# Preamble reordering: a four-bank PSUM tensor for projection and gate, a new order of the weight-tile turns, and matching moves on the PE, ACT and DVE streams

A Trainium2 kernel in raw Bass, reviewed for correctness before it was run.

## The reference

~~~python
import numpy as np
import jax
import jax.numpy as jnp
def _softmax(x, axis=-1):
    return jax.nn.softmax(x, axis=axis)
def _gelu(x):
    return jax.nn.gelu(x, approximate=True)
def _silu(x):
    return jax.nn.silu(x)
def _sigmoid(x):
    return jax.nn.sigmoid(x)
def _layernorm(x, axis=-1, eps=1e-05):
    m = jnp.mean(x, axis=axis, keepdims=True)
    v = jnp.var(x, axis=axis, keepdims=True)
    return (x - m) / jnp.sqrt(v + eps)
def _scatter_add(tgt, idx, src, axis=0):
    return tgt.at[idx].add(src)
def _segment_sum(src, seg, n):
    return jax.ops.segment_sum(src, seg, n)
kernel_name = 'mk_cond_resid_d2_seqx_r4_0ec575'
def setup_inputs(seed: int=0):
    np.random.seed(seed)
    _w = jnp.asarray
    def _rec_inputs():
        import jax
        import jax.numpy as jnp
        _rk = jax.random.key(seed)
        x = -0.0003929 + 0.9999 * jax.random.normal(jax.random.fold_in(_rk, 1), (64, 64, 1024), jnp.float32)
        _lenS = 64 - jax.random.randint(jax.random.fold_in(_rk, 7), (64,), 0, max(1, 64 // 4) + 1, jnp.int32)
        _lenS2 = 64 - jax.random.randint(jax.random.fold_in(_rk, 8), (64,), 0, max(1, 64 // 4) + 1, jnp.int32)
        itok_B_8_3872 = jax.random.randint(jax.random.fold_in(_rk, 11), (64,), 8, 3873, jnp.int32)
        itok_B_0_7 = jax.random.randint(jax.random.fold_in(_rk, 12), (64,), 0, 8, jnp.int32)
        return (x, itok_B_8_3872, itok_B_0_7)
    x, itok_B_8_3872, itok_B_0_7 = _rec_inputs()
    def _L0_cond_setup():
        import math
        import jax, jax.numpy as jnp
        import numpy as np
        H, N, B, L = (64, 64, 16, 1024)
        DT_MIN, DT_MAX = (0.001, 0.1)
        def _get_kernel(log_dt, C, log_A_real, A_imag, length):
            Cc = C[..., 0] + 1j * C[..., 1]
            dt = jnp.exp(log_dt)
            A = -jnp.exp(log_A_real) + 1j * A_imag
            dtA = A * dt[:, None]
            P = dtA[:, :, None] * jnp.arange(length, dtype=jnp.float32)
            Cs = Cc * (jnp.exp(dtA) - 1.0) / A
            K = 2.0 * jnp.einsum('hn,hnl->hl', Cs, jnp.exp(P)).real
            return K
        key = jax.random.key(seed)
        ks = jax.random.split(key, 6)
        u = jax.random.normal(ks[0], (B, H, L), dtype=jnp.float32)
        length = jax.random.randint(ks[1], (B,), 0, L)
        log_dt = jax.random.uniform(ks[2], (H,), dtype=jnp.float32) * (math.log(DT_MAX) - math.log(DT_MIN)) + math.log(DT_MIN)
        C = jax.random.normal(ks[3], (H, N, 2), dtype=jnp.float32)
        log_A_real = jnp.log(0.5 * jnp.ones((H, N), dtype=jnp.float32))
        A_imag = math.pi * jnp.broadcast_to(jnp.arange(N, dtype=jnp.float32), (H, N))
        D = jax.random.normal(ks[4], (H,), dtype=jnp.float32)
        return {'u': u, 'length': length, 'log_dt': log_dt, 'C': C, 'log_A_real': log_A_real, 'A_imag': A_imag, 'D': D}
    _L0_cond_all = _L0_cond_setup()
    _L0_cond_in = {k: v for k, v in _L0_cond_all.items() if k in ('log_dt', 'C', 'log_A_real', 'A_imag', 'D')}
    del _L0_cond_all
    def _L1_cond_setup():
        import jax, jax.numpy as jnp
        import numpy as np
        TOP_K = 2
        LANG_BIAS = 5.0
        SCALING = 32.0 / 16.0
        LANGUAGE_PAD_ID = -1
        key = jax.random.key(seed)
        ks = jax.random.split(key, 6)
        B, T, D, O, E, R = (4, 512, 1024, 1024, 8, 16)
        x = jax.random.normal(ks[0], (B, T, D), dtype=jnp.float32)
        language_ids = jax.random.randint(ks[1], (B,), 0, E).astype(jnp.int64)
        W = jax.random.normal(ks[2], (O, D), dtype=jnp.float32) * (1.0 / np.sqrt(D))
        Wr = jax.random.normal(ks[3], (E, D), dtype=jnp.float32) * (1.0 / np.sqrt(D))
        A = jax.random.normal(ks[4], (E, R, D), dtype=jnp.float32) * (1.0 / np.sqrt(D))
        Bm = jax.random.normal(ks[5], (O, R), dtype=jnp.float32) * 0.0
        Bm = jnp.broadcast_to(Bm, (E, O, R)) + jax.random.normal(ks[5], (E, O, R), dtype=jnp.float32) * 0.02
        return {'x': x, 'language_ids': language_ids, 'W': W, 'Wr': Wr, 'A': A, 'B': Bm}
    _L1_cond_all = _L1_cond_setup()
    _L1_cond_in = {k: v for k, v in _L1_cond_all.items() if k in ('W', 'Wr', 'A', 'B')}
    del _L1_cond_all
    return {'x': x, 'itok_B_8_3872': itok_B_8_3872, 'itok_B_0_7': itok_B_0_7, 'L0_cond_log_dt': _L0_cond_in['log_dt'], 'L0_cond_C': _L0_cond_in['C'], 'L0_cond_log_A_real': _L0_cond_in['log_A_real'], 'L0_cond_A_imag': _L0_cond_in['A_imag'], 'L0_cond_D': _L0_cond_in['D'], 'L1_cond_W': _L1_cond_in['W'], 'L1_cond_Wr': _L1_cond_in['Wr'], 'L1_cond_A': _L1_cond_in['A'], 'L1_cond_B': _L1_cond_in['B']}
def reference(x, itok_B_8_3872, itok_B_0_7, L0_cond_log_dt, L0_cond_C, L0_cond_log_A_real, L0_cond_A_imag, L0_cond_D, L1_cond_W, L1_cond_Wr, L1_cond_A, L1_cond_B):
    import jax
    import jax.numpy as jnp
    def _L0_cond_ref(u, length, log_dt, C, log_A_real, A_imag, D):
        import math
        import jax, jax.numpy as jnp
        import numpy as np
        H, N, B, L = (64, 64, 16, 1024)
        DT_MIN, DT_MAX = (0.001, 0.1)
        def _get_kernel(log_dt, C, log_A_real, A_imag, length):
            Cc = C[..., 0] + 1j * C[..., 1]
            dt = jnp.exp(log_dt)
            A = -jnp.exp(log_A_real) + 1j * A_imag
            dtA = A * dt[:, None]
            P = dtA[:, :, None] * jnp.arange(length, dtype=jnp.float32)
            Cs = Cc * (jnp.exp(dtA) - 1.0) / A
            K = 2.0 * jnp.einsum('hn,hnl->hl', Cs, jnp.exp(P)).real
            return K
        Bq, Hq, Lq = u.shape
        mask = (jnp.arange(Lq) < length[:, None]).astype(u.dtype)
        u_m = u * mask[:, None, :]
        kernel = _get_kernel(log_dt, C, log_A_real, A_imag, Lq)
        n = 2 * Lq
        k_f = jnp.fft.rfft(kernel, n=n)
        u_f = jnp.fft.rfft(u_m, n=n)
        y = jnp.fft.irfft(u_f * k_f, n=n)[..., :Lq]
        y = y + u_m * D[:, None]
        return y * mask[:, None, :]
    def _L1_cond_ref(x, language_ids, W, Wr, A, B):
        import jax, jax.numpy as jnp
        import numpy as np
        TOP_K = 2
        LANG_BIAS = 5.0
        SCALING = 32.0 / 16.0
        LANGUAGE_PAD_ID = -1
        base = jnp.einsum('btd,od->bto', x, W)
        E = Wr.shape[0]
        logits = jnp.einsum('btd,ed->bte', x.astype(jnp.float32), Wr.astype(jnp.float32))
        expert_targets = language_ids
        valid = expert_targets >= 0
        tgt = jnp.where(valid, expert_targets, 0)
        bias = jax.nn.one_hot(tgt, E, dtype=logits.dtype) * LANG_BIAS
        bias = jnp.where(valid[:, None], bias, 0.0)
        logits = logits + bias[:, None, :]
        topw, topi = jax.lax.top_k(logits, TOP_K)
        weights = jax.nn.softmax(topw, axis=-1)
        gates = jnp.sum(jax.nn.one_hot(topi, E, dtype=weights.dtype) * weights[..., None], axis=-2)
        gates = gates.astype(x.dtype)
        h = jnp.einsum('btd,erd->bter', x, A)
        lora_out = jnp.einsum('bter,bte,eor->bto', h, gates, B)
        return base + SCALING * lora_out
    x = x + _L0_cond_ref(x, itok_B_8_3872, L0_cond_log_dt, L0_cond_C, L0_cond_log_A_real, L0_cond_A_imag, L0_cond_D)
    x = x + _L1_cond_ref(x, itok_B_0_7, L1_cond_W, L1_cond_Wr, L1_cond_A, L1_cond_B)
    return x
_drawn_inputs = setup_inputs
def setup_inputs(seed=0):
    import zlib
    import numpy as np
    out = dict(_drawn_inputs(seed))
    spreads = {'L0_cond_log_A_real': (-0.6931471824645996, 0.2)}
    factors = {}
    for name, (base, spread) in spreads.items():
        noise = np.random.default_rng([zlib.crc32(name.encode()), seed]).standard_normal(out[name].shape)
        drawn = base * np.exp(spread * noise) if base else spread * noise
        out[name] = jnp.asarray(drawn.astype(out[name].dtype))
    for name, factor in factors.items():
        out[name] = (out[name] * factor).astype(out[name].dtype)
    return out
~~~

## The kernel before

This version passed the check below.

Parts that the change does not touch are left out, as marked.

~~~python
import math
from contextlib import ExitStack
import concourse.bass as bass
from concourse import mybir
F32 = mybir.dt.float32
F32R = mybir.dt.float32r
I32 = mybir.dt.int32
U32 = mybir.dt.uint32
ALU = mybir.AluOpType
ACT = mybir.ActivationFunctionType
P = 128
SEQS, HEADS, LEN = 64, 64, 1024
MODES = 64
CH = LEN // P
PAIRS = HEADS // 2
LEAD = 2
EXPERTS, RANK = 8, 16
ER = EXPERTS * RANK
LANG_BIAS, SCALING = 5.0, 2.0
WCOLS = LEN + ER + EXPERTS
BANKS = [(0, 388), (388, 776), (776, WCOLS)]
GATE = BANKS[2]
H0 = LEN - GATE[0]
L0 = H0 + ER
KPITCH = LEN + P
NA, NB = 16, 64
POS = NB + NA
KG = 8
KGROUPS = HEADS // KG
MAGIC = 1.5 * 2.0 ** 23
LN2_HI, LN2_LO = 0.693359375, -2.12194440054690583e-4
TWO_PI = 6.283185
def cond_resid_kernel(nc, x, lengths, languages, log_dt, C, log_A_real, A_imag, D, W, Wr, A, B, out):
    kpad = nc.dram_tensor("kpad", (HEADS, KPITCH), F32, kind="Internal").ap()
    with ExitStack() as ctx:
        def sb(name, shape, dt=F32):
            return ctx.enter_context(nc.sbuf_tensor(name, shape, dt))
        def pb(name, shape):
            return ctx.enter_context(nc.psum_tensor(name, shape, F32))
        def sem(name):
            return ctx.enter_context(nc.semaphore(name))
# ... lines 42 to 66 left out
        half_sum = sb("half_sum", [P, 1])
        weight = sb("weight", [P, 2])
        gate1 = sb("gate1", [P, EXPERTS])
        gate2 = sb("gate2", [P, EXPERTS])
# ... lines 71 to 83 left out
        d_one = sb("d_one", [NA, HEADS])
        logs = sb("logs", [HEADS, MODES + 1])
        exps = sb("exps", [HEADS, MODES + 1])
        ex_k = sb("ex_k", [HEADS, MODES + 1])
        ex_q = sb("ex_q", [HEADS, MODES + 1])
        ex_2k = sb("ex_2k", [HEADS, MODES + 1], I32)
        zeros = sb("zeros", [HEADS, P])
        len_i = sb("len_i", [P, SEQS], I32)
# ... lines 92 to 100 left out
        w_rows = [rows[1][:, :], result[0][:, :], result[1][:, :], xt1_rows] + half1 + [result[0][:, :], result[1][:, :]]
        a_rows = rows[0][:, :]
        flat0 = toe[0][:, :, :].rearrange("p a b -> p (a b)")
        (a_im, dt_im, revs, whole, sin1, sin_half, expo, tanh_half, em1, cos1, e_re, e_im, norm, n_re, n_im, g_re,
         g_im, t1, t2, t3, t4) = [flat0[0:HEADS, n * MODES:(n + 1) * MODES] for n in range(21)]
        par = flat0[0:HEADS, 21 * MODES:29 * MODES].rearrange("h (k q) -> h k q", k=4)
        c_in = flat0[0:HEADS, 29 * MODES:31 * MODES].rearrange("h (n c) -> h n c", c=2)
        halves = (slice(0, MODES), slice(MODES, P))
        dt_re, turns = par[:, 0, 0:MODES], par[:, 1, 0:MODES]
        a_re, step_h = exps[:, 0:MODES], exps[:, MODES:MODES + 1]
        px = pb("px", [P, CH, P])
        pc = pb("pc", [P, 2, CH, SEQS])
        pm = pb("pm", [P, 3, 512])
        pg = pb("pg", [P, 512])
        k_psum = pg[0:NA, :].rearrange("a (h b) -> a h b", h=KG)
        in_pc = pc[:, :, :, :].rearrange("p h c b -> p (h c b)").rearrange("p (c o) -> p c o", c=CH)
        in_pm = pm[:, 0:2, :].rearrange("p n f -> p (n f)").rearrange("p (c o) -> p c o", c=CH)
        in_px = px[:, :, :]
        W_, A_, WR_, B_ = range(4)
        places = [(W_, in_pc), (W_, in_pm), (W_, in_px), (B_, in_pc), (W_, in_pm), (W_, in_px), (W_, in_pc),
                  (W_, in_pm), (W_, in_px), (A_, in_pm), (WR_, in_px)]
        TILE = []
        for what, place in places:
            c0 = {W_: P * sum(t[0] == W_ for t in TILE), A_: LEN, WR_: LEN + ER, B_: 0}[what]
            TILE.append((what, place, slice(c0, c0 + (EXPERTS if what == WR_ else P))))
        X1_TURN = 7
        def w_tile(n):
            return [k for k, t in enumerate(TILE) if t[0] == W_][n]
        def tile_views(k, wide, narrow):
            what, place, at = TILE[k]
            if what == B_:
                return place, narrow[:, :].rearrange("e (p o) -> e o p", o=8)
            if what == WR_:
                place = place.rearrange("p c o -> p (c o)")[:, 0:CH * EXPERTS].rearrange("p (c e) -> p c e", c=CH)
            return place, wide[:, :, at]
        rows_in = [sem(f"rows_in{s}") for s in range(2)]
        toe_half = sem("toe_half")
        toe_in = [sem(f"toe_in{s}") for s in range(2)]
# ... lines 139 to 142 left out
        ulo_ready = sem("ulo_ready")
        thi_ready = sem("thi_ready")
        tlo_ready = sem("tlo_ready")
        conv_done = sem("conv_done")
        merged = sem("merged")
# ... lines 148 to 153 left out
        gt_full = sem("gt_full")
        gthi_ready = sem("gthi_ready")
        gtlo_ready = sem("gtlo_ready")
        proj_done = sem("proj_done")
        pm_free = sem("pm_free")
        wt_full = sem("wt_full")
        whi_ready = sem("whi_ready")
        wlo_ready = sem("wlo_ready")
        w_in = [sem(f"w_in{n}") for n in range(CH)]
        a_in, b_in, wr_in = sem("a_in"), sem("b_in"), sem("wr_in")
        b_ready = sem("b_ready")
        thi_half, tlo_half = sem("thi_half"), sem("tlo_half")
        par_in, d_in, small_in = sem("par_in"), sem("d_in"), sem("small_in")
        ident_ready = sem("ident_ready")
        consts = sem("consts")
        tables = sem("tables")
        par_act = sem("par_act")
        par_dve = sem("par_dve")
        prm_full, prm_ready = sem("prm_full"), sem("prm_ready")
        prod_ready = sem("prod_ready")
        angle_step = sem("angle_step")
        angle_ready = sem("angle_ready")
        mag_ready, wave_ready = sem("mag_ready"), sem("wave_ready")
        fac_step, fac_ready = sem("fac_step"), sem("fac_ready")
        k_full, k_copied, k_ready, k_stored = sem("k_full"), sem("k_copied"), sem("k_ready"), sem("k_stored")
        pad_stored = sem("pad_stored")
        block = ctx.enter_context(nc.Block())
        BODY = KG // 2
        LAST = PAIRS // BODY - 1
        WTILES = len(TILE)
        TILE_A, TILE_B = [[t[0] for t in TILE].index(what) for what in (A_, B_)]
        START = 16
        ROUTER = 9
        TABLES = 7
        A_STEPS = 25
        PAR_STEPS = 61
        @block.sync
        def _(sp):
            sp.dma_start(logs[:, MODES:MODES + 1], log_dt.rearrange("(h a) -> h a", a=1)).then_inc(par_in, 16)
            sp.dma_start(logs[:, 0:MODES], log_A_real).then_inc(par_in, 16)
            sp.dma_start(a_im, A_imag).then_inc(par_in, 16)
            sp.dma_start(c_in, C).then_inc(par_in, 16)
            def load_rows(b, m):
                i, s = BODY * b + m, m % 2
                for h in range(2):
                    sp.dma_start(rows[s][h * SEQS:(h + 1) * SEQS, :],
                                 bass.AP(x.tensor, (2 * i + h) * LEN, [[HEADS * LEN, SEQS], [1, LEN]])
                                 ).then_inc(rows_in[s], 16)
            def load_toe(b, m):
                i, s = BODY * b + m, m % 2
                sp.dma_start(toe[s][:, :, :],
                             bass.AP(kpad.tensor, i * (2 * KPITCH), [[1, P], [KPITCH, 2], [1, LEN]])
# ... lines 206 to 217 left out
            sp.wait_ge(tables, 1)
            sp.dma_start(d_row[NA - 1:NA, :], D.rearrange("(a h) -> a h", a=1)).then_inc(d_in, 16)
            sp.dma_start(wr_rows[:, :], bass.AP(Wr.tensor, 0, [[P, CH], [LEN, EXPERTS], [1, P]])).then_inc(wr_in, 16)
            sp.wait_ge(px_full, 1)
            sp.dma_start(a_rows, A.rearrange("e r d -> (e r) d")).then_inc(a_in, 16)
            sp.wait_ge(b_ready, 1)
            load_w(4)
            sp.wait_ge(wt_full, w_tile(0) + 1)
            load_rows(0, 1)
            sp.wait_ge(wt_full, w_tile(2) + 1)
            load_w(6)
            load_w(7)
# ... lines 230 to 232 left out
            sp.dma_start(kpad[:, LEN:KPITCH], zeros[:, :]).then_inc(pad_stored, 16)
            sp.dma_start(len_i[:, :], bass.AP(lengths.tensor, 0, [[0, P], [1, SEQS]])).then_inc(small_in, 16)
            for h in range(2):
                sp.dma_start(lang_i[h * SEQS:(h + 1) * SEQS, :],
                             languages.rearrange("(b a) -> b a", a=1)).then_inc(small_in, 16)
            store_kernels(0)
            sp.wait_ge(pad_stored, 16)
            sp.wait_ge(k_stored, 16)
            sp.wait_ge(prm_full, 2)
            for h, loaded in enumerate((toe_half, toe_in[0])):
                sp.dma_start(toe[0][:, h, :], bass.AP(kpad.tensor, h * KPITCH, [[1, P], [1, LEN]])
                             ).then_inc(loaded, 16)
            sp.wait_ge(wt_full, w_tile(5) + 1)
            load_toe(0, 1)
            def step(b, m):
# ... lines 248 to 250 left out
                if m + 2 >= BODY:
                    sp.wait_ge(k_stored, 16 * b + 32)
                sp.wait_ge(thi_ready, i + 1)
                sp.wait_ge(tlo_ready, i + 1)
                load_toe(b, m + 2)
            sp.wait_ge(wt_full, TILE_A + 1)
# ... lines 257 to 261 left out
            for m in range(BODY - 2):
                sp.wait_ge(px_full, BODY * LAST + m + 1)
                load_rows(LAST, m + 2)
                sp.wait_ge(thi_ready, BODY * LAST + m + 1)
                sp.wait_ge(tlo_ready, BODY * LAST + m + 1)
                load_toe(LAST, m + 2)
        @block.gpsimd
        def _(pool):
# ... lines 270 to 273 left out
            nc.gpsimd.iota(pos[:, 0:NB], [[-1, NB]], base=NB - 1, channel_multiplier=0,
                           allow_small_or_imprecise_dtypes=True).then_inc(consts, 1)
            nc.gpsimd.iota(pos[:, NB:POS], [[-NB, NA]], base=NB * (NA - 1), channel_multiplier=0,
                           allow_small_or_imprecise_dtypes=True).then_inc(consts, 1)
            nc.gpsimd.memset(zeros[:, :], 0.0).then_inc(consts, 1)
            nc.gpsimd.iota(sample_no[:, :], [[P, CH]], base=0, channel_multiplier=1,
                           allow_small_or_imprecise_dtypes=True).then_inc(consts, 1)
            nc.gpsimd.iota(expert_no[:, :], [[1, EXPERTS]], base=0, channel_multiplier=0,
                           allow_small_or_imprecise_dtypes=True).then_inc(consts, 1)
            for s in range(2):
                nc.gpsimd.memset(u_hi[s][:, 0:LEAD, :].bitcast(F32), 0.0).then_inc(consts, 1)
                nc.gpsimd.memset(u_lo[s][:, 0:LEAD, :].bitcast(F32), 0.0).then_inc(consts, 1)
            pool.wait_ge(consts, 6)
            pool.wait_ge(prm_ready, 1)
            def products(g):
                heads = bass.ds(g * KG, KG)
# ... lines 290 to 303 left out
        def _(act):
            def weight(k):
                act.wait_ge(wt_full, k + 1)
                turned, hi = tile_views(k, w_hi, bt_hi)
                nc.scalar.activation(hi, turned, ACT.Copy).then_inc(whi_ready, 1)
            def copy_parameters(k):
                act.wait_ge(prm_full, k // 2 + 1)
                nc.scalar.activation(prm[:, k:k + 2, :],
                                     pg[:, k * HEADS:(k + 2) * HEADS].rearrange("p (k h) -> p k h", k=2), ACT.Copy
                                     ).then_inc(prm_ready, 1)
            def magnitudes(g):
                act.wait_ge(prod_ready, 2 * g + 2)
                nc.scalar.activation(mag[:, :, :], mag[:, :, :], ACT.Exp).then_inc(mag_ready, 1)
            def waves(g):
                act.wait_ge(angle_ready, g + 1)
                nc.scalar.activation(wave[:, :, :], wave[:, :, :], ACT.Sin, scale=-TWO_PI, bias=phase[:, 2:3]
# ... lines 320 to 322 left out
            def copy_kernels(g):
                act.wait_ge(k_full, g + 1)
                nc.scalar.activation(k_rows[:, :, :], k_psum, ACT.Copy).then_inc(k_copied, 1)
            def split_rows(b, m, first=False):
                i, s = BODY * b + m, m % 2
                act.wait_ge(px_full, i + 1)
                if not first:
                    act.wait_ge(ylo_ready, i - 1)
                nc.scalar.activation(xt[s][:, :, :], px[:, :, :], ACT.Copy).then_inc(xt_ready, 1)
                if not first:
                    act.wait_ge(conv_done, i - 1)
                nc.scalar.activation(u_hi[s][:, LEAD:LEAD + CH, :], px[:, :, :], ACT.Copy).then_inc(uhi_ready, 1)
            def split_toe(b, m):
                s = m % 2
                act.wait_ge(toe_in[s], 32 * b + 16 * (m // 2 + 1))
                nc.scalar.activation(t_hi[s][:, :, :], toe_f[s], ACT.Copy).then_inc(thi_ready, 1)
            def split_y(b, m):
                s = m % 2
                act.wait_ge(merged, BODY * b + m + 1)
                nc.scalar.activation(y_hi[s][:, :, :], xt[s][:, :, :], ACT.Copy).then_inc(yhi_ready, 1)
            def finish(b, m, kernels=False):
# ... lines 344 to 347 left out
                if kernels:
                    magnitudes(b + 1)
                    waves(b + 1)
                act.wait_ge(gt_full, i + 1)
                nc.scalar.activation(gt_hi[:, :], pg[:, 0:P], ACT.Copy).then_inc(gthi_ready, 1)
                act.wait_ge(proj_done, i + 1)
                act.wait_ge(result_dma[s], START + 64 * b + 32 * (m // 2))
                for n, (c0, c1) in enumerate(BANKS):
                    c1 = min(c1, LEN)
                    ins = nc.scalar.activation(result[s][:, c0:c1], pm[:, n, 0:c1 - c0], ACT.Copy)
                ins.then_inc(pm_free, 1)
                act.wait_ge(pm_free, i + 2)
                for h in range(2):
                    act.dma_start(bass.AP(out.tensor, (2 * i + h) * LEN, [[HEADS * LEN, SEQS], [1, LEN]]),
                                  result[s][h * SEQS:(h + 1) * SEQS, :]).then_inc(result_dma[s], 16)
            act.sem_inc(pm_free, 1)
            for s in range(2):
                act.sem_inc(result_dma[s], START)
            act.wait_ge(px_full, 1)
            nc.scalar.activation(xt[0][:, :, :], px[:, :, :], ACT.Copy).then_inc(xt_ready, 1)
            copy_parameters(0)
            nc.scalar.activation(tanh_half, dt_re, ACT.Tanh, scale=0.5).then_inc(par_act, 1)
            nc.scalar.activation(sin1, turns, ACT.Sin, scale=TWO_PI).then_inc(par_act, 1)
            nc.scalar.activation(sin_half, turns, ACT.Sin, scale=TWO_PI / 2).then_inc(par_act, 1)
            nc.scalar.activation(u_hi[0][:, LEAD:LEAD + CH, :], px[:, :, :], ACT.Copy).then_inc(uhi_ready, 1)
            weight(0)
            waves(0)
            magnitudes(0)
            copy_parameters(2)
            weight(1)
            weight(2)
            copy_kernels(0)
            for k in range(3, X1_TURN):
                weight(k)
            split_rows(0, 1, first=True)
            for h, (loaded, half) in enumerate(((toe_half, thi_half), (toe_in[0], thi_ready))):
                act.wait_ge(loaded, 16)
                nc.scalar.activation(t_hi[0][:, h, :], toe_f[0][:, h, :], ACT.Copy).then_inc(half, 1)
            for k in range(X1_TURN, WTILES):
                weight(k)
            split_toe(0, 1)
            split_y(0, 0)
            def step(b, m, rows_left=True, kernels=True):
                if rows_left:
                    act.wait_ge(conv_done, BODY * b + m + 1)
                    split_toe(b, m + 2)
                    split_rows(b, m + 2)
                split_y(b, m + 1)
# ... lines 396 to 407 left out
        def _(dve):
# ... lines 409 to 421 left out
            def angles(g):
# ... lines 423 to 428 left out
                vec.scalar_tensor_tensor(out=wave[:, :, :], in0=wave[:, :, :], scalar=MAGIC, in1=turn[:, :, :],
                                         op0=ALU.subtract, op1=ALU.subtract)
                vec.scalar_tensor_tensor(out=wave2[:, :, :], in0=wave2[:, :, :], scalar=MAGIC, in1=far,
                                         op0=ALU.subtract, op1=ALU.subtract).then_inc(angle_ready, 1)
            def exact_exp(out, x, n, behind):
                k, q, two_k = ex_k[:, 0:n], ex_q[:, 0:n], ex_2k[:, 0:n]
                yield par_step(vec.tensor_scalar(k, x, 1.0 / math.log(2.0), MAGIC, ALU.mult, ALU.add), behind)
                yield par_step(vec.tensor_scalar(k, k, MAGIC, -126.0, ALU.subtract, ALU.max), behind)
                yield par_step(vec.tensor_scalar(k, k, 127.0, None, ALU.min), behind)
                yield par_step(vec.scalar_tensor_tensor(out=out, in0=k, scalar=-LN2_HI, in1=x,
                                                        op0=ALU.mult, op1=ALU.add), behind)
                yield par_step(vec.scalar_tensor_tensor(out=out, in0=k, scalar=-LN2_LO, in1=out,
                                                        op0=ALU.mult, op1=ALU.add), behind)
                yield par_step(vec.tensor_scalar(q, out, 1.0 / math.factorial(7), None, ALU.mult), behind)
                for m in range(6, 0, -1):
                    yield par_step(vec.scalar_tensor_tensor(out=q, in0=q, scalar=1.0 / math.factorial(m), in1=out,
                                                            op0=ALU.add, op1=ALU.mult), behind)
                yield par_step(vec.tensor_scalar(two_k, k, 127.0, 2.0 ** 23, ALU.add, ALU.mult), behind)
                yield par_step(vec.scalar_tensor_tensor(out=out, in0=q, scalar=1.0, in1=two_k.bitcast(F32),
                                                        op0=ALU.add, op1=ALU.mult), behind)
            dve.wait_ge(par_in, 64)
            for _ in exact_exp(exps[:, :], logs[:, :], MODES + 1, 0):
                pass
            par_step(vec.tensor_scalar(dt_im, a_im, step_h[:, :], None, ALU.mult), 1)
            par_step(vec.tensor_scalar(dt_re, a_re, step_h[:, :], -1.0, ALU.mult, ALU.mult), 1)
            decay_exp = exact_exp(expo, dt_re, MODES, 1)
            par_step(vec.tensor_scalar(revs, dt_im, 1.0 / (2.0 * math.pi), None, ALU.mult), 1)
            next(decay_exp)
            par_step(vec.tensor_scalar(whole, revs, MAGIC, None, ALU.add), 1)
            next(decay_exp)
            par_step(vec.tensor_scalar(whole, whole, MAGIC, None, ALU.subtract), 1)
            next(decay_exp)
            par_step(vec.tensor_tensor(par[:, 1, halves[0]], revs, whole, ALU.subtract), 1)
            par_step(vec.tensor_tensor(par[:, 1, halves[1]], revs, whole, ALU.subtract), 1)
            par_step(vec.tensor_scalar(par[:, 0, halves[1]], dt_re, 1.0, None, ALU.mult), 0)
            assert n_par[0] == A_STEPS
# ... lines 465 to 485 left out
            next(decay_exp)
            par_step(vec.tensor_tensor(g_re, t1, t2, ALU.subtract), 1)
            par_step(vec.tensor_tensor(g_im, t3, t4, ALU.add), 1)
            angles(0)
# ... lines 490 to 505 left out
            assert n_par[0] == PAR_STEPS
            def low_weight(k):
                dve.wait_ge(whi_ready, k + 1)
                turned, hi = tile_views(k, w_hi, bt_hi)
                vec.tensor_tensor(tile_views(k, w_lo, bt_lo)[1], turned, hi.bitcast(F32), ALU.subtract
                                  ).then_inc(wlo_ready, 1)
            def factors(g):
                heads = bass.ds(g * KG, KG)
                far = wave[:, :, NB:POS]
# ... lines 515 to 525 left out
            def first_samples(g):
                dve.wait_ge(k_copied, g + 1)
                at0 = k_rows[:, :, NB - 1:NB].rearrange("p h q -> p (h q)")
                vec.tensor_tensor(at0, at0, d_one[:, bass.ds(g * KG, KG)], ALU.add).then_inc(k_ready, 1)
            def split_rows(b, m, first=False):
                i, s = BODY * b + m, m % 2
                dve.wait_ge(xt_ready, i + 1)
# ... lines 533 to 536 left out
                vec.tensor_tensor(u_lo[s][:, at, :], xt[s][:, :, :], u_hi[s][:, at, :].bitcast(F32), ALU.subtract
                                  ).then_inc(ulo_ready, 1)
            def split_toe(b, m):
                s = m % 2
                dve.wait_ge(thi_ready, BODY * b + m + 1)
                vec.tensor_tensor(t_lo[s][:, :, :], toe_f[s], t_hi[s][:, :, :].bitcast(F32), ALU.subtract
                                  ).then_inc(tlo_ready, 1)
            def hold():
                vec.tensor_copy(held[:, :], lang_f[:, :])
            def merge(b, m):
# ... lines 547 to 553 left out
                dve.wait_ge(yhi_ready, i + 1)
                vec.tensor_tensor(y_lo[s][:, :, :], xt[s][:, :, :], y_hi[s][:, :, :].bitcast(F32), ALU.subtract
                                  ).then_inc(ylo_ready, 1)
            def route(b, m):
                i = BODY * b + m
                gate = pm[:, 2, :]
                base = ROUTER * i
                dve.wait_ge(gate_done, i + 1)
# ... lines 562 to 573 left out
                dve.wait_ge(router, base + 5)
                vec.reciprocal(weight[:, 0:1], half_sum[:, :]).then_inc(router, 1)
                dve.wait_ge(router, base + 6)
                vec.tensor_tensor(weight[:, 1:2], weight[:, 0:1], ratio[:, :], ALU.mult).then_inc(router, 1)
                vec.tensor_scalar(gate1[:, :], expert_no[:, :], top_no[:, 0:1], weight[:, 0:1],
                                  ALU.is_equal, ALU.mult)
                dve.wait_ge(router, base + 7)
                vec.tensor_scalar(gate2[:, :], expert_no[:, :], top_no[:, 1:2], weight[:, 1:2],
                                  ALU.is_equal, ALU.mult).then_inc(router, 1)
                dve.wait_ge(router, base + 8)
                vec.tensor_tensor(gates[:, :], gate1[:, :], gate2[:, :], ALU.add).then_inc(router, 1)
                dve.wait_ge(router, base + 9)
                vec.tensor_tensor(gated[:, :, :], gate[:, H0:L0].rearrange("p (e r) -> p e r", e=EXPERTS),
                                  gates[:, :].unsqueeze(2).to_broadcast([P, EXPERTS, RANK]), ALU.mult
                                  ).then_inc(gated_ready, 1)
                dve.wait_ge(gthi_ready, i + 1)
                vec.tensor_tensor(gt_lo[:, :], pg[:, 0:P], gt_hi[:, :].bitcast(F32), ALU.subtract
                                  ).then_inc(gtlo_ready, 1)
            low_weight(0)
            dve.wait_ge(prm_ready, 2)
            factors(0)
            dve.wait_ge(d_in, 16)
            dve.wait_ge(ident_ready, 1)
            vec.tensor_scalar(d_one[:, :], d_row[:, :], ident[0:NA, NA - 1:NA], None, ALU.add).then_inc(tables, 1)
            low_weight(1)
            low_weight(2)
            dve.wait_ge(tables, 3)
            first_samples(0)
            split_rows(0, 0, first=True)
            for k in range(3, X1_TURN):
                low_weight(k)
            split_rows(0, 1, first=True)
            dve.wait_ge(small_in, 48)
            dve.wait_ge(consts, 6)
            vec.tensor_copy(len_f[:, :], len_i[:, :]).then_inc(tables, 1)
            vec.tensor_copy(lang_f[:, :], lang_i[:, :]).then_inc(tables, 1)
            dve.wait_ge(tables, 5)
            vec.tensor_tensor(valid[:, :, :], sample_no[:, :].unsqueeze(2).to_broadcast([P, CH, SEQS]),
                              len_f[:, :].unsqueeze(1).to_broadcast([P, CH, SEQS]), ALU.is_lt).then_inc(tables, 1)
            vec.tensor_scalar(bias[:, :], expert_no[:, :], lang_f[:, :], LANG_BIAS, ALU.is_equal, ALU.mult
                              ).then_inc(tables, 1)
            for h, (hi, lo) in enumerate(((thi_half, tlo_half), (thi_ready, tlo_ready))):
                dve.wait_ge(hi, 1)
                vec.tensor_tensor(t_lo[0][:, h, :], toe_f[0][:, h, :], t_hi[0][:, h, :].bitcast(F32), ALU.subtract
                                  ).then_inc(lo, 1)
            for k in range(X1_TURN, WTILES):
                low_weight(k)
            split_toe(0, 1)
            dve.wait_ge(tables, TABLES)
            merge(0, 0)
            def step(b, m, rows_left=True, kernels=True):
                if kernels and m == 0:
                    angles(b + 1)
                if kernels and m == 1:
                    factors(b + 1)
                if rows_left:
                    split_toe(b, m + 2)
                    split_rows(b, m + 2)
                merge(b, m + 1)
                if kernels and m == 1:
# ... lines 634 to 640 left out
            route(LAST, BODY - 1)
        @block.tensor
        def _(pe):
            pe.wait_ge(ident_ready, 1)
            def turn_weight(k):
                what, place, at = TILE[k]
                loaded, staged = {W_: (w_in[at.start // P], w_rows[at.start // P]) if what == W_ else None,
                                  A_: (a_in, a_rows), WR_: (wr_in, wr_rows), B_: (b_ready, b_sorted)}[what]
                pe.wait_ge(loaded, 1 if what == B_ else 16)
                before = [j for j in range(k) if TILE[j][1] is place]
                if before:
                    pe.wait_ge(wlo_ready, before[-1] + 1)
                if place is in_px:
                    pe.wait_ge(uhi_ready, 1 if k < X1_TURN else 2)
                if what == WR_:
                    place = place.rearrange("p c o -> p (c o)")
                    nc.tensor.transpose(place[:, 0:CH * EXPERTS], staged[:, :], ident[0:CH * EXPERTS, 0:CH * EXPERTS]
                                        ).then_inc(wt_full, 1)
                    return
                for c in range(CH):
                    chunk = (staged[:, c, :, :].rearrange("p e r -> p (e r)") if what == B_
                             else staged[:, c * P:(c + 1) * P])
                    ins = nc.tensor.matmul(place[:, c, :], chunk, ident[:, :], is_transpose=True,
                                           start=c % 4 == 0, stop=True, skip_group_check=True)
                if what == W_:
                    ins = nc.tensor.matmul(place[:, at.start // P, :], ident[:, :], ident[:, :], start=False, stop=True,
                                           skip_group_check=True)
                ins.then_inc(wt_full, 1)
            def turn_parameters(k):
                for n in (k, k + 1):
                    ins = nc.tensor.transpose(pg[:, n * HEADS:(n + 1) * HEADS], par[:, n, :],
                                              ident[0:HEADS, 0:HEADS])
                ins.then_inc(prm_full, 1)
            def make_kernels(g):
                pe.wait_ge(fac_ready, g + 1)
                for h in range(KG):
                    ins = nc.tensor.matmul(k_psum[:, h, :], wave[:, h, NB:POS], wave[:, h, 0:NB],
                                           start=True, stop=True)
                ins.then_inc(k_full, 1)
            def turn_rows(b, m, first=False):
                i, s = BODY * b + m, m % 2
                pe.wait_ge(rows_in[s], 64 * b + 32 * (m // 2 + 1))
                if not first:
                    pe.wait_ge(uhi_ready, i)
                for c in range(CH):
                    ins = nc.tensor.transpose(px[:, c, :], rows[s][:, c * P:(c + 1) * P], ident[:, :])
                ins.then_inc(px_full, 1)
            def convolve(b, m, first=False):
                i, s = BODY * b + m, m % 2
                pe.wait_ge(uhi_ready, i + 1)
                pe.wait_ge(ulo_ready, i + 1)
                if first:
                    pe.wait_ge(thi_half, 1)
                    pe.wait_ge(tlo_half, 1)
                    pe.wait_ge(consts, 10)
                    pe.wait_ge(wlo_ready, w_tile(4) + 1)
                else:
                    pe.wait_ge(thi_ready, i + 1)
                    pe.wait_ge(tlo_ready, i + 1)
                    pe.wait_ge(merged, i)
                for h in range(2):
                    if first and h == 1:
                        pe.wait_ge(thi_ready, 1)
                        pe.wait_ge(tlo_ready, 1)
                    tok = slice(h * SEQS, (h + 1) * SEQS)
                    for d in range(CH):
                        lead = max(0, d - (CH - 1 - LEAD))
                        n = CH - d + lead
                        for t, u in ((t_hi, u_hi), (t_hi, u_lo), (t_lo, u_hi)):
                            ins = nc.tensor.matmul(pc[:, h, CH - n:CH, :], t[s][:, h, d * P:(d + 1) * P],
                                                   u[s][:, LEAD - lead:LEAD - lead + n, tok],
                                                   start=(d == 0 and u is u_hi and t is t_hi),
                                                   stop=(d == CH - 1 and t is t_lo))
                ins.then_inc(conv_done, 1)
            def project(b, m):
# ... lines 716 to 719 left out
                for n in (2, 0, 1):
                    c0, c1 = BANKS[n]
                    for c in range(CH):
                        if n == 1 and c == CH // 2:
                            pe.wait_ge(gated_ready, i + 1)
                            if m == 1:
                                pe.wait_ge(k_copied, b + 2 if b is not LAST else KGROUPS)
                            nc.tensor.transpose(pg[:, 0:P], gated[:, :, :].rearrange("p e r -> p (e r)"), ident[:, :]
                                                ).then_inc(gt_full, 1)
                        for y, w in ((y_hi, w_hi), (y_lo, w_hi), (y_hi, w_lo)):
                            ins = nc.tensor.matmul(pm[:, n, 0:c1 - c0], y[s][:, c, :], w[:, c, c0:c1],
                                                   start=(c == 0 and y is y_hi and w is w_hi),
                                                   stop=(c == CH - 1 and w is w_lo), skip_group_check=True)
                    if n == 2:
                        ins.then_inc(gate_done, 1)
                pe.wait_ge(gthi_ready, i + 1)
                pe.wait_ge(gtlo_ready, i + 1)
                for n, (c0, c1) in enumerate(BANKS):
                    c1 = min(c1, LEN)
                    for g, w in ((gt_hi, bt_hi), (gt_lo, bt_hi), (gt_hi, bt_lo)):
                        ins = nc.tensor.matmul(pm[:, n, 0:c1 - c0], g[:, :], w[:, c0:c1], start=False,
                                               stop=w is bt_lo, skip_group_check=True)
                ins.then_inc(proj_done, 1)
            turn_rows(0, 0, first=True)
            pe.wait_ge(par_dve, A_STEPS)
            turn_parameters(0)
            for k in range(3):
                turn_weight(k)
            pe.wait_ge(par_dve, PAR_STEPS)
            turn_parameters(2)
            pe.wait_ge(prm_ready, 2)
            make_kernels(0)
            for k in range(3, X1_TURN):
                turn_weight(k)
            pe.wait_ge(wlo_ready, X1_TURN - 1)
            turn_rows(0, 1)
            convolve(0, 0, first=True)
            for k in range(X1_TURN, WTILES):
                turn_weight(k)
            pe.wait_ge(wlo_ready, WTILES)
            def step(b, m, rows_left=True, kernels=True):
                convolve(b, m + 1)
                if rows_left:
                    turn_rows(b, m + 2)
                if kernels and m == 1:
                    make_kernels(b + 1)
                project(b, m)
            with pe.Fori(0, LAST) as b:
                for m in range(BODY):
                    step(b, m)
            for m in range(BODY - 1):
                step(LAST, m, rows_left=m < BODY - 2, kernels=False)
            project(LAST, BODY - 1)
_INS = ["x", "itok_B_8_3872", "itok_B_0_7", "L0_cond_log_dt", "L0_cond_C", "L0_cond_log_A_real", "L0_cond_A_imag",
        "L0_cond_D", "L1_cond_W", "L1_cond_Wr", "L1_cond_A", "L1_cond_B"]
def kernel(**inputs):
# ... lines 776 to 781 left out
    for name in _INS:
        a = _np.ascontiguousarray(inputs[name])
        arrays[f"in_{name}"] = a
        args.append(nc.dram_tensor(f"in_{name}", a.shape, _mybir.dt.from_np(a.dtype), kind="ExternalInput").ap())
    args.append(nc.dram_tensor("out_0", (SEQS, HEADS, LEN), _mybir.dt.float32, kind="ExternalOutput").ap())
# ... lines 787 to 790 left out
~~~

## The change

The change shortens the path to the first convolution. The projection banks and the gate bank become one PSUM tensor, so the router and A tiles can be turned in its upper two banks while the W tiles rotate through the other pairs. ACT and DVE put the first kernel group's exponentials, sines and factors ahead of the weight splits. All weight turns are issued before the first convolution, the length and language tables are built later, and the first exponential starts as soon as its own two loads arrive.

~~~diff
--- before.py
+++ after.py
@@ -109,22 +109,24 @@
         dt_re, turns = par[:, 0, 0:MODES], par[:, 1, 0:MODES]
         a_re, step_h = exps[:, 0:MODES], exps[:, MODES:MODES + 1]
         px = pb("px", [P, CH, P])
         pc = pb("pc", [P, 2, CH, SEQS])
-        pm = pb("pm", [P, 3, 512])
-        pg = pb("pg", [P, 512])
+        pmg = pb("pmg", [P, 4, 512])
+        pm = pmg[:, 0:3, :]
+        pg = pmg[:, 3, :]
         k_psum = pg[0:NA, :].rearrange("a (h b) -> a h b", h=KG)
         in_pc = pc[:, :, :, :].rearrange("p h c b -> p (h c b)").rearrange("p (c o) -> p c o", c=CH)
         in_pm = pm[:, 0:2, :].rearrange("p n f -> p (n f)").rearrange("p (c o) -> p c o", c=CH)
+        in_pg = pmg[:, 2:4, :].rearrange("p n f -> p (n f)").rearrange("p (c o) -> p c o", c=CH)
         in_px = px[:, :, :]
         W_, A_, WR_, B_ = range(4)
-        places = [(W_, in_pc), (W_, in_pm), (W_, in_px), (B_, in_pc), (W_, in_pm), (W_, in_px), (W_, in_pc),
-                  (W_, in_pm), (W_, in_px), (A_, in_pm), (WR_, in_px)]
+        places = [(W_, in_pc), (WR_, in_pg), (W_, in_pm), (W_, in_px), (B_, in_pc), (W_, in_pm), (W_, in_px),
+                  (A_, in_pg), (W_, in_pc), (W_, in_pm), (W_, in_px)]
         TILE = []
         for what, place in places:
             c0 = {W_: P * sum(t[0] == W_ for t in TILE), A_: LEN, WR_: LEN + ER, B_: 0}[what]
             TILE.append((what, place, slice(c0, c0 + (EXPERTS if what == WR_ else P))))
-        X1_TURN = 7
+        X1_TURN = 9
         def w_tile(n):
             return [k for k, t in enumerate(TILE) if t[0] == W_][n]
         def tile_views(k, wide, narrow):
             what, place, at = TILE[k]
@@ -162,9 +164,9 @@
         w_in = [sem(f"w_in{n}") for n in range(CH)]
         a_in, b_in, wr_in = sem("a_in"), sem("b_in"), sem("wr_in")
         b_ready = sem("b_ready")
         thi_half, tlo_half = sem("thi_half"), sem("tlo_half")
-        par_in, d_in, small_in = sem("par_in"), sem("d_in"), sem("small_in")
+        logs_in, par_in, d_in, small_in = sem("logs_in"), sem("par_in"), sem("d_in"), sem("small_in")
         ident_ready = sem("ident_ready")
         consts = sem("consts")
         tables = sem("tables")
         par_act = sem("par_act")
@@ -188,10 +190,10 @@
         A_STEPS = 25
         PAR_STEPS = 61
         @block.sync
         def _(sp):
-            sp.dma_start(logs[:, MODES:MODES + 1], log_dt.rearrange("(h a) -> h a", a=1)).then_inc(par_in, 16)
-            sp.dma_start(logs[:, 0:MODES], log_A_real).then_inc(par_in, 16)
+            sp.dma_start(logs[:, MODES:MODES + 1], log_dt.rearrange("(h a) -> h a", a=1)).then_inc(logs_in, 16)
+            sp.dma_start(logs[:, 0:MODES], log_A_real).then_inc(logs_in, 16)
             sp.dma_start(a_im, A_imag).then_inc(par_in, 16)
             sp.dma_start(c_in, C).then_inc(par_in, 16)
             def load_rows(b, m):
                 i, s = BODY * b + m, m % 2
@@ -368,15 +370,14 @@
             copy_parameters(0)
             nc.scalar.activation(tanh_half, dt_re, ACT.Tanh, scale=0.5).then_inc(par_act, 1)
             nc.scalar.activation(sin1, turns, ACT.Sin, scale=TWO_PI).then_inc(par_act, 1)
             nc.scalar.activation(sin_half, turns, ACT.Sin, scale=TWO_PI / 2).then_inc(par_act, 1)
+            magnitudes(0)
+            waves(0)
             nc.scalar.activation(u_hi[0][:, LEAD:LEAD + CH, :], px[:, :, :], ACT.Copy).then_inc(uhi_ready, 1)
-            weight(0)
-            waves(0)
-            magnitudes(0)
             copy_parameters(2)
-            weight(1)
-            weight(2)
+            for k in range(3):
+                weight(k)
             copy_kernels(0)
             for k in range(3, X1_TURN):
                 weight(k)
             split_rows(0, 1, first=True)
@@ -445,11 +446,12 @@
                                                             op0=ALU.add, op1=ALU.mult), behind)
                 yield par_step(vec.tensor_scalar(two_k, k, 127.0, 2.0 ** 23, ALU.add, ALU.mult), behind)
                 yield par_step(vec.scalar_tensor_tensor(out=out, in0=q, scalar=1.0, in1=two_k.bitcast(F32),
                                                         op0=ALU.add, op1=ALU.mult), behind)
-            dve.wait_ge(par_in, 64)
+            dve.wait_ge(logs_in, 32)
             for _ in exact_exp(exps[:, :], logs[:, :], MODES + 1, 0):
                 pass
+            dve.wait_ge(par_in, 32)
             par_step(vec.tensor_scalar(dt_im, a_im, step_h[:, :], None, ALU.mult), 1)
             par_step(vec.tensor_scalar(dt_re, a_re, step_h[:, :], -1.0, ALU.mult, ALU.mult), 1)
             decay_exp = exact_exp(expo, dt_re, MODES, 1)
             par_step(vec.tensor_scalar(revs, dt_im, 1.0 / (2.0 * math.pi), None, ALU.mult), 1)
@@ -588,22 +590,28 @@
                                   ).then_inc(gated_ready, 1)
                 dve.wait_ge(gthi_ready, i + 1)
                 vec.tensor_tensor(gt_lo[:, :], pg[:, 0:P], gt_hi[:, :].bitcast(F32), ALU.subtract
                                   ).then_inc(gtlo_ready, 1)
-            low_weight(0)
-            dve.wait_ge(prm_ready, 2)
-            factors(0)
             dve.wait_ge(d_in, 16)
             dve.wait_ge(ident_ready, 1)
             vec.tensor_scalar(d_one[:, :], d_row[:, :], ident[0:NA, NA - 1:NA], None, ALU.add).then_inc(tables, 1)
-            low_weight(1)
-            low_weight(2)
+            dve.wait_ge(prm_ready, 2)
+            factors(0)
+            for k in range(3):
+                low_weight(k)
             dve.wait_ge(tables, 3)
             first_samples(0)
             split_rows(0, 0, first=True)
             for k in range(3, X1_TURN):
                 low_weight(k)
             split_rows(0, 1, first=True)
+            for h, (hi, lo) in enumerate(((thi_half, tlo_half), (thi_ready, tlo_ready))):
+                dve.wait_ge(hi, 1)
+                vec.tensor_tensor(t_lo[0][:, h, :], toe_f[0][:, h, :], t_hi[0][:, h, :].bitcast(F32), ALU.subtract
+                                  ).then_inc(lo, 1)
+            for k in range(X1_TURN, WTILES):
+                low_weight(k)
+            split_toe(0, 1)
             dve.wait_ge(small_in, 48)
             dve.wait_ge(consts, 6)
             vec.tensor_copy(len_f[:, :], len_i[:, :]).then_inc(tables, 1)
             vec.tensor_copy(lang_f[:, :], lang_i[:, :]).then_inc(tables, 1)
@@ -611,15 +619,8 @@
             vec.tensor_tensor(valid[:, :, :], sample_no[:, :].unsqueeze(2).to_broadcast([P, CH, SEQS]),
                               len_f[:, :].unsqueeze(1).to_broadcast([P, CH, SEQS]), ALU.is_lt).then_inc(tables, 1)
             vec.tensor_scalar(bias[:, :], expert_no[:, :], lang_f[:, :], LANG_BIAS, ALU.is_equal, ALU.mult
                               ).then_inc(tables, 1)
-            for h, (hi, lo) in enumerate(((thi_half, tlo_half), (thi_ready, tlo_ready))):
-                dve.wait_ge(hi, 1)
-                vec.tensor_tensor(t_lo[0][:, h, :], toe_f[0][:, h, :], t_hi[0][:, h, :].bitcast(F32), ALU.subtract
-                                  ).then_inc(lo, 1)
-            for k in range(X1_TURN, WTILES):
-                low_weight(k)
-            split_toe(0, 1)
             dve.wait_ge(tables, TABLES)
             merge(0, 0)
             def step(b, m, rows_left=True, kernels=True):
                 if kernels and m == 0:
@@ -649,8 +650,10 @@
                 pe.wait_ge(loaded, 1 if what == B_ else 16)
                 before = [j for j in range(k) if TILE[j][1] is place]
                 if before:
                     pe.wait_ge(wlo_ready, before[-1] + 1)
+                if what == A_:
+                    pe.wait_ge(k_copied, 1)
                 if place is in_px:
                     pe.wait_ge(uhi_ready, 1 if k < X1_TURN else 2)
                 if what == WR_:
                     place = place.rearrange("p c o -> p (c o)")
@@ -692,9 +695,9 @@
                 if first:
                     pe.wait_ge(thi_half, 1)
                     pe.wait_ge(tlo_half, 1)
                     pe.wait_ge(consts, 10)
-                    pe.wait_ge(wlo_ready, w_tile(4) + 1)
+                    pe.wait_ge(wlo_ready, w_tile(5) + 1)
                 else:
                     pe.wait_ge(thi_ready, i + 1)
                     pe.wait_ge(tlo_ready, i + 1)
                     pe.wait_ge(merged, i)
@@ -742,21 +745,21 @@
                 ins.then_inc(proj_done, 1)
             turn_rows(0, 0, first=True)
             pe.wait_ge(par_dve, A_STEPS)
             turn_parameters(0)
-            for k in range(3):
+            for k in range(4):
                 turn_weight(k)
             pe.wait_ge(par_dve, PAR_STEPS)
             turn_parameters(2)
             pe.wait_ge(prm_ready, 2)
             make_kernels(0)
-            for k in range(3, X1_TURN):
+            for k in range(4, X1_TURN):
                 turn_weight(k)
-            pe.wait_ge(wlo_ready, X1_TURN - 1)
+            pe.wait_ge(wlo_ready, w_tile(4) + 1)
             turn_rows(0, 1)
-            convolve(0, 0, first=True)
             for k in range(X1_TURN, WTILES):
                 turn_weight(k)
+            convolve(0, 0, first=True)
             pe.wait_ge(wlo_ready, WTILES)
             def step(b, m, rows_left=True, kernels=True):
                 convolve(b, m + 1)
                 if rows_left:
~~~

## The check

The check is the build for the chip, then a run in the instruction-level simulator with its race detector on. The run must end, and the outputs must be finite and agree with the reference within bounds. The ways it can end:

A. it passes
B. a data race: two accesses to the same memory (SBUF, PSUM or DRAM) that nothing orders, a PSUM bank conflict among them
C. a semaphore race: a wait that different increments can meet, or an increment or clear that is not ordered with a wait and can change what the wait sees
D. deadlock or hang: instructions wait on each other for ever, whether the build finds the cycle, the simulator stops, or the run times out
E. NaN or inf turns up in an output or on the way
F. wrong values: finite, but they differ from the reference by more than the check allows
G. a read of memory that was never written or still holds another tile's data, or an access out of bounds
H. the build refuses the kernel: no space, an operand or instruction that the hardware rules do not allow, or a check of the builder such as low-precision accumulation
I. the chip stops the program with an error

## The review, before the run

**Tile order.** `places` now gives k: 0 W0/pc, 1 WR/pg, 2 W1/pm, 3 W2/px, 4 B/pc, 5 W3/pm, 6 W4/px, 7 A/pg, 8 W5/pc, 9 W6/pm, 10 W7/px. So `TILE_B`=4, `TILE_A`=7, `w_tile(2)`=3, `w_tile(4)`=6 and `w_tile(5)`=8.

**PSUM banks.** px uses 2, pc 2 and pmg 4, which makes eight.
- **pc:** tile 4 waits `wlo_ready` 1 and tile 8 waits 5. The first `convolve` waits `w_tile(5) + 1` = 9. Safe.
- **pm, banks 0 and 1:** tile 5 waits 3 and tile 9 waits 6. `project` follows `pe.wait_ge(wlo_ready, WTILES)`. Safe.
- **px:** tile 3 waits `uhi_ready` 1, after both ACT reads of px. Tile 6 waits `wlo_ready` 4. `turn_rows(0, 1)` waits 7. Tile 10 waits 7 and `uhi_ready` 2, because 10 ≥ `X1_TURN`. Safe.
- **Bank 2:** WR takes 64 columns there. A comes next and waits `wlo_ready` 2. Safe.
- **Bank 3:** this is the least trusted place, because `in_pg` overlaps `pg` and the `is place` test cannot see that. Its users up to the first gate transpose are the parameter turns, `make_kernels(0)`, the upper half of A, and then that transpose. `make_kernels` follows `prm_ready` 2. A follows `pe.wait_ge(k_copied, 1)`, after ACT has copied `k_psum`. The gate transpose follows `wlo_ready` 11. WR stays out of bank 3, so turning it between the two `turn_parameters` calls is harmless.
- **Accumulate flags:** `start=c % 4 == 0` falls on the first chunk of each of banks 2 and 3, so the written bits are cleared per bank as needed.

**Deadlock.** PE needs `uhi_ready` 1 (tile 3) before `turn_parameters(2)`. On ACT that copy sits behind `magnitudes(0)` and `waves(0)`. These need the pool products (after `prm_ready` 1) and DVE `angles(0)`.
- Both rest on `turn_parameters(0)`, issued earlier. No cycle.
- Next come `copy_parameters(2)`, `factors(0)`, `make_kernels(0)`, `weight(0..2)` and `copy_kernels(0)`. PE tile 4 needs only `wlo_ready` 1 and `b_ready`. No cycle.
- DVE waits for `d_in` early. SP issues that load after `tables` 1, which must come before `d_one`. WR's load is issued next to it.
- Tiles 9 and 10 need `w_in[6]` and `w_in[7]`, loaded after `wt_full` 4, and `uhi_ready` 2. None of these needs the first convolution.
- ACT and DVE both take the Toeplitz halves before tiles 9 and 10, so their orders agree. Those halves need `k_stored`, whose chain ends at `first_samples(0)`.

**SBUF staging.**
- result[0] and result[1] are reloaded after W1 and W2 are turned (`wt_full` 4).
- rows[1] is reloaded after W0.
- toe[1] is loaded after W5 (`wt_full` 9).
- rows[0] is reloaded after A (8).
- xt[1], which stages W3, is overwritten only after `px_full` 2, behind tile 5 on PE.
- toe[0], which holds the parameter scratch, still waits `prm_full` 2.

**Semaphore counts.** `logs_in` receives 2×16 and is waited at 32. `par_in` now receives 2×16 and is waited at 32, before `a_im` is read. `tables` still reaches 3 at `d_one`, 5 after the two casts and 7 before `merge(0, 0)`. The loop entry counts are unchanged: `px_full` 2, `uhi_ready` 2, `thi_ready` 2.

**DVE moves.** `valid` and `bias` are built later but before `merge`. The code moved ahead of them (`split_toe`, `low_weight`) reads neither `lang_f` nor `len_f`. `magnitudes` before `waves` is the order `finish` already uses, and the two work on different buffers.

**Shapes and numerics.** `pm` and `pg` become access patterns of one tensor, and their slices keep the same strides within a partition. The WR view stays `[P, 8, 8]`. No arithmetic changes.

**Residual doubt.** Aliases or waits in code not shown could still bite, such as a second wait on `par_in` 64.

Chances: A 87%, B 4%, C 1%, D 4%, E 1%, F 1%, G 1%, H 1%, I 0%.

Forecast: A

## The result

The version passed the check.

## Which parts matter

Each of these was run through the same check:

- the change without its part at lines 592 to 606 (from `low_weight(0)`) of the kernel before: deadlocked ("DeadlockException: Deadlock detected! / simulate(): machine quiescent with 10 timeline(s) still parked — deadlock: /   core 0 I-1385: parked on SemWait { wait: SyncWait { sync_type: semaphore, id: 142, ant_name: Some("tlo_half"), wait_mode: sem_ge_imm, wait_value: Some(1), wait_reg: None }, receive_overhead_ns: 12 }")
- the change without its part at lines 696 to 759 (from `pe.wait_ge(wlo_ready, w_tile(4) + 1)`) of the kernel before: passed the check

## Why

The pass rests on three things: order inside the shared bank, order between the PE, ACT and DVE streams, and increments that still match their waits after code moved.

**Bank 3.** `in_pg` covers banks 2 and 3 of `pmg`, and `pg` is bank 3. The test `TILE[j][1] is place` cannot see that overlap. Three facts, with the unchanged waits on `par_dve` at `PAR_STEPS` ahead of `turn_parameters(2)` and on `prm_ready` 2 ahead of `make_kernels(0)`, order its users up to the first gate transpose.
- WR fills only `CH * EXPERTS` = 64 columns, all in bank 2, so turning it before `turn_parameters(2)` leaves the parameters alone.
- A is tile 7, and it waits `pe.wait_ge(k_copied, 1)` after `make_kernels(0)`.
- The gate transpose follows `pe.wait_ge(wlo_ready, WTILES)`.

The `k_copied` wait has a second path behind it. Tile 6, in px, waits `wlo_ready` 4. DVE runs `low_weight(3)` only after `first_samples(0)`, which itself waits `k_copied` 1. Removing the explicit wait alone was not run. Swapping A and WR would put A at tile 1, ahead of `make_kernels(0)` on PE, where its own `k_copied` wait could not be met and PE would hang (not run).

**ACT and PE.** On PE, tile 3 stands before `turn_parameters(2)` and waits `uhi_ready` 1. On ACT, the copy into `u_hi[0]` stands before `copy_parameters(2)`, which waits `prm_full` 2. The copy that PE needs is therefore never behind the wait that PE must satisfy. With the two ACT lines exchanged, each engine would wait for the other (not run).

**Toeplitz halves on DVE.** The loop that increments `tlo_half` was removed from below the `bias` line and inserted after `split_rows(0, 1, first=True)`. In the first partial run the insertion was left out while the removal stayed.
- The waiter is PE's `pe.wait_ge(tlo_half, 1)`, the only printed wait on that semaphore. On PE it stands after the whole tile loop.
- There is no holder, because no printed instruction increments `tlo_half` any more.

The tool reports a wait parked on `tlo_half` with value 1. That run also had `low_weight(0)` back ahead of `factors(0)`. For PE to reach the wait, every tile turn and the `uhi_ready`, `ulo_ready` and `thi_half` waits before it had been met. The old head order is therefore not what stopped it. The hang shows that the insertion and the removal belong together.

**pc before the first convolution.** Tile 8 (W5) uses `in_pc`, and `convolve` now waits `w_tile(5) + 1` = 9. The second partial run restored the old PE lines: a wait for 7 there, tile 3 behind `make_kernels(0)`, a wait for 8 before `turn_rows(0, 1)`, and the convolution ahead of tiles 9 and 10. It passed.

The code gives a reason. With `X1_TURN` = 9, both `weight(8)` on ACT and `low_weight(8)` on DVE precede the Toeplitz halves on their own engines. `thi_half` and `tlo_half` therefore already stand behind both readers of tile 8. The 9 states the dependency directly, but it is not the only thing ordering pc.

**Loads.** The wait on `par_in` at 64 became `logs_in` 32 and `par_in` 32, with two DMAs of 16 on each. The second wait precedes the first read of `a_im`.

**Not settled.** No run isolates the `k_copied` wait, the ACT order or the split of `par_in`. Whether the reorder saves time is not shown. Some lines are left out, so aliases inside them are closed only by the pass.

## On a chip

The pass does not show the accuracy of the first group's factors on a chip. The Trainium skill's page on ScalarE activation LUTs says Exp is a table approximation with measured error of up to 165 ULP, and nothing shown compares chip values with the reference. No timing from a chip is shown either.

## The review in hindsight

The forecast was right. The step that decided it was naming bank 3 as least trusted because "`in_pg` overlaps `pg` and the `is place` test cannot see that". The review then ordered the four users it lists one by one. The ACT and PE order was also worked through to "No cycle". The pass agrees with that, and so does the first partial run, where PE got past those waits; the second put tile 3 behind `turn_parameters(2)` and does not test that order.

The pc line is right: "The first `convolve` waits `w_tile(5) + 1` = 9. Safe." It names one wait and does not mention that others also order pc. The run with the old value of 7 passed. The DVE order already showed why: `low_weight` up to tile 8 precedes the line that increments `tlo_half`, and the convolution waits for that.

The review also took the moved Toeplitz block as an order question only ("so their orders agree"). It did not note that `tlo_half` has one printed source; the first partial run shows the hang when the move loses it.

## What to carry to other kernels

When two views share a PSUM bank, a reuse check that compares the view objects misses the overlap, so list every user of the bank and find what orders each pair. When a block that increments a semaphore is moved, check that it still exists exactly once; the run that kept the removal and dropped the insertion hung on `tlo_half`. Before calling a wait the one that protects a buffer, look for another wait that already stands behind the same reader in its engine's program order.
